# A change to a kernel

A Trainium2 kernel in raw Bass. Each change is traced through the code before it is run; then its result is given, and at the end why.

## The inputs

From the reference program:

~~~python
kernel_name = 'mk_gnn_ffn_d2_gnn_r64_843c2a'
~~~

The reference program's inputs, by name, type and shape:

~~~text
x: float32 [10000, 512]
src: int32 [5000]
dst: int32 [5000]
edge_attr_8: float32 [5000, 8]
L0_gnn_gamma: float32 [3, 512]
L0_gnn_beta: float32 [3, 512]
L0_gnn_W: float32 [3, 512, 512]
L0_gnn_b: float32 [3, 512]
L0_ffn_W_router: float32 [512, 32]
L0_ffn_b_router: float32 [32]
L0_ffn_W_up: float32 [8, 512, 1365]
L0_ffn_b_up: float32 [8, 1365]
L0_ffn_W_down: float32 [32, 1365, 512]
L0_ffn_b_down: float32 [32, 512]
L1_gnn_Wq: float32 [512, 512]
L1_gnn_bq: float32 [512]
L1_gnn_Wk: float32 [512, 512]
L1_gnn_bk: float32 [512]
L1_gnn_Wv: float32 [512, 512]
L1_gnn_bv: float32 [512]
L1_gnn_Wo: float32 [512, 512]
L1_gnn_bo: float32 [512]
L1_ffn_router_w: float32 [512, 8]
L1_ffn_w1: float32 [8, 512, 32]
L1_ffn_b1: float32 [8, 32]
L1_ffn_w2: float32 [8, 32, 512]
L1_ffn_b2: float32 [8, 512]
~~~

## The kernel

This version passes the check below. Parts that the changes do not touch are left out, as marked.

~~~python
from contextlib import ExitStack
import concourse.bass as bass
from concourse import mybir
F32 = mybir.dt.float32
BF16 = mybir.dt.bfloat16
I32 = mybir.dt.int32
U32 = mybir.dt.uint32
F32R = mybir.dt.float32r
ALU = mybir.AluOpType
ACT = mybir.ActivationFunctionType
AX = mybir.AxisListType
P = 128
# ... lines 13 to 24 left out
    def sb(self, name, shape, dt=F32):
        return self.stack.enter_context(self.nc.sbuf_tensor(f"{self.name}_{name}", shape, dt))
    def ps(self, name, shape, dt=F32):
        return self.stack.enter_context(self.nc.psum_tensor(f"{self.name}_{name}", shape, dt))
    def sem(self, name):
        self.used.append(self.nc.alloc_semaphore(f"{self.name}_{name}"))
        return self.used[-1]
    def sems(self, name, n):
        return [self.sem(f"{name}{i}") for i in range(n)]
    def block(self):
        return self.stack.enter_context(self.nc.Block())
class Chain:
    def __init__(self, eng, sem, per_tile=0):
        self.eng, self.sem, self.per_tile, self.base, self.n = eng, sem, per_tile, 0, 0
    def at(self, t):
        self.base, self.n = t * self.per_tile, 0
    def __call__(self, ins):
        self.go(ins)
        self.wait(self.n)
    def go(self, ins):
        self.n += 1
        ins.then_inc(self.sem, 1)
    def wait(self, n):
        self.eng.wait_ge(self.sem, self.base + n)
    def end(self):
        assert self.n == self.per_tile, (self.n, self.per_tile)
def tiles(eng, n, stages, ring=2):
    most = max(lag for lag, _ in stages)
    start = -(-(most + ring) // ring) * ring
    stop = start + max(0, (n - 1 - start) // ring) * ring
    def step(s, r):
        for lag, f in stages:
            if not isinstance(s, int) or 0 <= s - lag < n:
                f(s - lag, (r - lag) % ring)
    for s in range(start):
        step(s, s)
    if stop > start:
        with eng.Fori(start // ring, stop // ring) as i:
            for r in range(ring):
                step(i * ring + r, r)
    for s in range(max(start, stop), n + most):
        step(s, s)
def at_least(eng, sem, t, back, scale=1):
    if not isinstance(t, int) or t - back >= 0:
        eng.wait_ge(sem, (t - back + 1) * scale)
def landed(eng, sems, t, j, ring, back=0):
    if not isinstance(t, int) or t - back * ring >= 0:
        eng.wait_ge(sems[j], (t - j + (1 - back) * ring) * (16 // ring))
def landed_n(eng, sems, t, j, ring, n, back=0):
    if not isinstance(t, int) or t - back * ring >= 0:
        eng.wait_ge(sems[j], (t - j + (1 - back) * ring) * (16 * n // ring))
def pair_landed(eng, sems, t, j, n, back=0):
# ... lines 77 to 79 left out
def layer_norm(v, chain, x, st, mv, rows, waited):
    chain(v.bn_stats(st[0:rows, :], x))
    v.sem_inc(waited, 1)
    chain(v.bn_aggr(mv[0:rows, 0:2], st[0:rows, :]))
    chain(v.tensor_scalar(mv[0:rows, 2:3], mv[0:rows, 1:2], EPS, None, ALU.add))
# ... lines 85 to 87 left out
    g.ident = top.sb("ident", [P, P])
    g.ones = top.sb("ones", [P, P])
    g.onesb = top.sb("onesb", [P, P], BF16)
    g.before = top.sb("before", [P, P])
    g.upto = top.sb("upto", [P, P], BF16)
    g.after = top.sb("after", [P, P])
    g.count = top.sb("count", [P, P])
    g.pidx = top.sb("pidx", [P, 1])
    g.minus_half = top.sb("minus_half", [P, 64])
# ... lines 97 to 119 left out
def index_tables(nc, g, place, recD, recS, edge0, src, dst, attr):
    ET, EP, NH, PAD, ZERO, N = g.ET, g.EP, g.NH, g.PAD, g.ZERO, g.N
    E = src.shape[0]
    FULL = E // ET
# ... lines 124 to 141 left out
        pick = ph.sb("pick", [NH, 2, 2, P])
# ... lines 143 to 145 left out
        earlier = ph.sb("earlier", [P, ET, 2])
        place_f = ph.sb("place_f", [P, 2, ET])
        deg = ph.sb("deg", [P, 2, ET])
        norm = ph.sb("norm", [P, 2, ET])
        psH = ph.ps("psH", [P, 2, 512])
        psL = ph.ps("psL", [P, 4, 512])
        psN = ph.ps("psN", [P, 512])
        keyed, padded, loaded, hot, summed, counted, totals, firsts, based, turned = (
            ph.sem(n) for n in ("keyed", "padded", "loaded", "hot", "summed", "counted", "totals", "firsts", "based", "turned"))
        picked, looked, look_step, degrees, norms, setup = (
            ph.sem(n) for n in ("picked", "looked", "look_step", "degrees", "norms", "setup"))
# ... lines 157 to 249 left out
            def take(t, j):
                at_least(v, looked, t, 0)
                chain.at(t)
                at_least(v, look_step, t, 1, 5)
                chain.go(v.tensor_tensor(prod[:, 0:3, :], psL[:, j, 0:3 * P].rearrange("p (c l) -> p c l", l=P),
                                         is_lo[:, 0, t, :].unsqueeze(1).to_broadcast([P, 3, P]), ALU.mult))
                chain.go(v.tensor_tensor(prod[:, 3:5, :], psL[:, 2 + j, 0:2 * P].rearrange("p (c l) -> p c l", l=P),
                                         is_lo[:, 1, t, :].unsqueeze(1).to_broadcast([P, 2, P]), ALU.mult))
                for n in range(2):
                    chain.go(v.scalar_tensor_tensor(same[:, n, :],
                                                    row[:, n, :].rearrange("p (q t) -> p t q", t=ET)[:, t, :],
                                                    keyf[:, n, bass.ds(t, 1)], g.after[:, :], ALU.is_equal, ALU.mult,
                                                    accum_out=earlier[:, t, n:n + 1]))
                chain.wait(2)
                chain.go(v.tensor_reduce(look[:, t, :], prod[:, :, :], AX.X, ALU.add))
                chain.end()
# ... lines 266 to 287 left out
def gcn_tables(nc, g, top):
    ET, EP = g.ET, g.EP
# ... lines 290 to 300 left out
        parts = ph.sb("parts", [1, 2, EP], F32R)
        turned = ph.sb("turned", [ET, 2, P])
        psT = ph.ps("psT", [P, 512])
        loaded, transposed, copied, stored, rows, step_done, one, scanned, high, split, placed = (
            ph.sem(n) for n in ("loaded", "transposed", "copied", "stored", "rows", "step", "one", "scanned", "high",
                                "split", "placed"))
# ... lines 307 to 360 left out
    D, NT, ET, R = g.D, g.NT, g.ET, 8
    assert NT in (2 * ET - 1, 2 * ET)
    with Phase(nc, "stats") as ph:
        xt = ph.sb("xt", [P, R, D])
        xn = ph.sb("xn", [P, R, D])
        xsq = ph.sb("xsq", [P, R, D])
        st = ph.sb("st", [P, R, 6])
        mv = ph.sb("mv", [P, R, 3])
        rstd = ph.sb("rstd", [P, R])
# ... lines 370 to 374 left out
        loaded, stored = ph.sems("loaded", R), ph.sems("stored", R // 2)
        cleared, stat_step, rooted, normed, squared, summed, all_summed, headed, staged, waited = (
            ph.sem(n) for n in ("cleared", "stat_step", "rooted", "normed", "squared", "summed", "all_summed", "headed",
                                "staged", "waited"))
# ... lines 379 to 401 left out
            def norm(t, j):
                r = node_rows(g, t)
                at_least(v, rooted, t, 0)
                at_least(v, summed, t, R)
                v.tensor_scalar(xn[0:r, j, :], xt[0:r, j, :], mv[0:r, j, 0:1], rstd[0:r, j:j + 1],
                                ALU.subtract, ALU.mult).then_inc(normed, 1)
# ... lines 408 to 457 left out
    D, ET, N, R = g.D, g.ET, g.N, 4
    C = D // P
    with Phase(nc, f"gcn{layer}") as ph:
        wt = ph.sb("wt", [P, C, D])
# ... lines 462 to 468 left out
        bias = ph.sb("bias", [P, D])
# ... lines 470 to 476 left out
        idx = ph.sb("idx", [P, R, 1], I32)
        xt = ph.sb("xt", [P, R, D])
        xn = ph.sb("xn", [P, R, D]) if first else xt
        st = ph.sb("st", [P, R, 6])
        mv = ph.sb("mv", [P, R, 3])
        rstd = ph.sb("rstd", [P, R])
# ... lines 483 to 490 left out
        psS = ph.ps("psS", [P, 512])
# ... lines 492 to 494 left out
        landed_x, stored = ph.sems("gathered", R), ph.sems("stored", R)
        weights, summed, moments, rooted_c, scaled, projected_c, ready, prep, vrow = (
            ph.sem(n) for n in ("weights", "summed", "moments", "rooted_c", "scaled", "projected_c", "ready", "prep", "vrow"))
        staged, stat_step, rooted, normed, aggregated, carried, wstaged, projected, rectified, differed, squared, \
            added = (ph.sem(n) for n in ("staged", "stat_step", "rooted", "normed", "aggregated", "carried", "wstaged",
                                              "projected", "rectified", "differed", "squared", "added"))
        high, low, vparts, w_high = ph.sem("high"), ph.sem("low"), ph.sem("vparts"), ph.sem("w_high")
        zeroed, zero_stored, waited = ph.sem("zeroed"), ph.sem("zero_stored"), ph.sem("waited")
# ... lines 503 to 660 left out
            def norm(s, j):
                at_least(v, rooted, s, 0)
                at_least(v, aggregated, s, R)
                v.tensor_scalar(xn[:, j, :], xt[:, j, :], mv[:, j, 0:1], rstd[:, j:j + 1],
                                ALU.subtract, ALU.mult).then_inc(normed, 1)
# ... lines 666 to 686 left out
def route(nc, g, x, W_router, b_router, probs):
    D, NT, N, R = g.D, g.NT, g.N, 4
    C = D // P
    X = W_router.shape[1]
    TT = probs.shape[1]
# ... lines 692 to 694 left out
        idx = ph.sb("idx", [P, R, 1], I32)
        xt = ph.sb("xt", [P, R, D])
        gt = ph.sb("gt", [P, R, D])
        xn = ph.sb("xn", [P, R, D])
        xT = ph.sb("xT", [P, R, D])
        st = ph.sb("st", [P, R, 6])
        mv = ph.sb("mv", [P, R, 3])
        rstd = ph.sb("rstd", [P, R])
        most = ph.sb("most", [P, TT])
        whole = ph.sb("whole", [P, TT])
        psT = ph.ps("psT", [P, 2, 512])
        psR = ph.ps("psR", [P, 2, 512])
        loaded, gathered, stored, nstored = (ph.sems(n, R) for n in ("loaded", "gathered", "stored", "nstored"))
        weights, staged, mixed, stat_step, rooted, normed, turned, copied, routed, taken, waited = (
            ph.sem(n) for n in ("weights", "staged", "mixed", "stat_step", "rooted", "normed", "turned", "copied",
                                "routed", "taken", "waited"))
# ... lines 711 to 766 left out
            def copy(t, j):
                r = node_rows(g, t)
                at_least(act, normed, t, 0)
                act.dma_start(g.xn[bass.ds(t * P, r), :], xn[0:r, j, :]).then_inc(nstored[j], 16)
                at_least(act, turned, t, 0)
                at_least(act, routed, t, R)
                act.copy(xT[:, j, :], psT[:, j % 2, :]).then_inc(copied, 1)
# ... lines 774 to 781 left out
            def mix(t, j):
                landed(v, loaded, t, j, R)
                landed(v, gathered, t, j, R)
                at_least(v, rooted, t, R)
                v.tensor_tensor(xt[:, j, :], xt[:, j, :], gt[:, j, :], ALU.add).then_inc(mixed, 1)
                at_least(v, mixed, t, 0)
                chain.at(t)
                layer_norm(v, chain, xt[:, j, :], st[:, j, :], mv[:, j, :], P, waited)
                chain.end()
            def norm(t, j):
                at_least(v, rooted, t, 0)
                at_least(v, turned, t, R)
                landed(v, nstored, t, j, R, 1)
                v.tensor_scalar(xn[:, j, :], xt[:, j, :], mv[:, j, 0:1], rstd[:, j:j + 1],
                                ALU.subtract, ALU.mult).then_inc(normed, 1)
            def take(t, j):
                at_least(v, routed, t, 0)
                if isinstance(t, int) and t == 0:
                    v.wait_ge(weights, 32)
                v.tensor_tensor(probs[:, t, :], psR[:, j % 2, 0:X], br[:, :], ALU.add).then_inc(taken, 1)
# ... lines 802 to 813 left out
def choose(nc, g, probs, K, upto_tile, in_tile):
    TT, X = probs.shape[1], probs.shape[2]
    Q = P // X
    J = TT // Q
# ... lines 818 to 820 left out
    with Phase(nc, "choose") as ph:
        turned = ph.sb("turned", [P, J, P])
        count = ph.sb("count", [P, 1])
# ... lines 824 to 830 left out
        both = ph.sb("both", [P, 2])
# ... lines 832 to 835 left out
        rank = ph.sb("rank", [P, TT, X])
# ... lines 837 to 843 left out
        summed, summed_sb, prefixed, marked, marks_pe, marks_sb, stored, final = (
# ... lines 845 to 965 left out
def slot_rows(nc, g, K, upto_tile, in_tile, tile_of, rest, row):
    X, TT = upto_tile.shape[1], upto_tile.shape[2]
    Q = tile_of.shape[1]
    S = K // Q
    with Phase(nc, "slots") as ph:
# ... lines 971 to 975 left out
        begun, found_step = ph.sem("begun"), ph.sem("found_step")
        block = ph.block()
        @block.gpsimd
        def _(pool):
            begin = Chain(pool, begun)
# ... lines 981 to 995 left out
def experts(nc, g, K, tile_of, rest, row, W_up, b_up, W_down, b_down):
    D, R, Q, X = g.D, 4, tile_of.shape[1], tile_of.shape[2]
    C = D // P
    GR = X // W_up.shape[0]
    F = W_up.shape[2]
    S = K // Q
    M = -(-F // P)
    FULL = F // P
# ... lines 1004 to 1014 left out
    with Phase(nc, "experts") as ph:
# ... lines 1016 to 1034 left out
        hid = ph.sb("hid", [P, 4, K])
        hid_hi = ph.sb("hid_hi", [P, M, K], F32R)
        hid_lo = ph.sb("hid_lo", [P, M, K], F32R)
        psT = ph.ps("psT", [P, 2, 512])
        psU = ph.ps("psU", [P, U, 512])
        psO = ph.ps("psO", [P, Q, 512])
# ... lines 1041 to 1043 left out
        staged, located, turned, x_high, x_low, up_high, up_low, dn_high, dn_low, upped, activated = (
            ph.sem(n) for n in ("staged", "located", "turned", "x_high", "x_low", "up_high", "up_low", "dn_high",
                                "dn_low", "upped", "activated"))
        hid_low, downed, out_step, waited = (ph.sem(n) for n in ("hid_low", "downed", "out_step", "waited"))
        block = ph.block()
        @block.sync
        def _(sp):
# ... lines 1051 to 1056 left out
            def load(e, j):
# ... lines 1058 to 1064 left out
                for k in range(B):
# ... lines 1066 to 1068 left out
                    whole = [m for m in batch[k] if m < FULL]
# ... lines 1070 to 1109 left out
        def _(pe):
            def turn(e, j, q):
# ... lines 1112 to 1153 left out
        def _(act):
# ... lines 1155 to 1172 left out
            def activate(e, j):
                for m in range(M):
# ... lines 1175 to 1180 left out
                    act.activation(hid_hi[0:width[m], m, :], psU[0:width[m], m % U, 0:K], ACT.Silu,
                                   bias=bup[0:width[m], bass.ds(e // GR, 1), m])
                    act.activation(hid[0:width[m], n, :], psU[0:width[m], m % U, 0:K], ACT.Silu,
                                   bias=bup[0:width[m], bass.ds(e // GR, 1), m]).then_inc(activated, 1)
# ... lines 1185 to 1241 left out
def attention_scores(nc, g, H, Wqkv, bqkv, score, value):
    D, ET = g.D, g.ET
    C, R, DK = D // P, 2, g.D // H
    with Phase(nc, "score") as ph:
# ... lines 1246 to 1249 left out
        bias = ph.sb("bias", [P, 3, D])
        idx = ph.sb("idx", [P, R, 2], I32)
        xt = ph.sb("xt", [P, R, 2, D])
        xn = ph.sb("xn", [P, R, 2, D])
        x_hi = ph.sb("x_hi", [P, R, 2, D], F32R)
        x_lo = ph.sb("x_lo", [P, R, 2, D], F32R)
        st = ph.sb("st", [P, R, 2, 6])
        mv = ph.sb("mv", [P, R, 2, 2])
        ve = ph.sb("ve", [P, R, 2])
        rstd = ph.sb("rstd", [P, R, 2])
# ... lines 1260 to 1262 left out
        psT = ph.ps("psT", [P, 2, 512])
        psP = ph.ps("psP", [P, 6, 512])
        gathered = ph.sems("gathered", R)
        weights, staged, stat_step, rooted, normed, turned, high, low, projected, score_step, waited = (
            ph.sem(n) for n in ("weights", "staged", "stat_step", "rooted", "normed", "turned", "high", "low",
                                "projected", "score_step", "waited"))
# ... lines 1269 to 1282 left out
        def _(pool):
            pool.wait_ge(edges, 16)
            def gather(t, j):
# ... lines 1286 to 1294 left out
            def root(t, j):
# ... lines 1296 to 1300 left out
        def _(pe):
# ... lines 1302 to 1304 left out
            def turn(t, j):
# ... lines 1306 to 1326 left out
        def _(act):
# ... lines 1328 to 1332 left out
            def heighten(t, j):
                at_least(act, projected, t, 2, 3)
                at_least(act, turned, t, 0, 2)
                act.copy(x_hi[:, j, :, :], psT[:, :, :]).then_inc(high, 1)
            tiles(act, ET, [(0, heighten)], R)
        @block.vector
        def _(v):
            v.wait_ge(weights, 96)
            v.wait_ge(edges, 16)
            for n in range(3):
                v.wait_ge(w_high, n + 1)
                ins = v.tensor_tensor(w_lo[:, n, :, :], raw[:, n * C:(n + 1) * C, :], w_hi[:, n, :, :], ALU.subtract)
# ... lines 1345 to 1347 left out
            def stats(t, j):
# ... lines 1349 to 1353 left out
                for n in range(2):
                    v.sem_inc(waited, 1)
# ... lines 1356 to 1358 left out
            def norm(t, j):
                at_least(v, rooted, t, 0)
                at_least(v, turned, t, R, 2)
                for n in range(2):
                    ins = v.tensor_scalar(xn[:, j, n, :], xt[:, j, n, :], mv[:, j, n, 0:1], rstd[:, j, n:n + 1],
                                          ALU.subtract, ALU.mult)
                ins.then_inc(normed, 1)
            def lower(t, j):
                at_least(v, high, t, 0)
                v.tensor_tensor(x_lo[:, j, :, :], psT[:, :, :], x_hi[:, j, :, :], ALU.subtract).then_inc(low, 1)
            def take(t, j):
                scores.at(t)
                if isinstance(t, int) and t == 0:
                    v.wait_ge(w_low, 1)
                v.wait_ge(projected, 3 * t + 1)
                scores(v.tensor_tensor(q[:, :], psP[:, j * 3, :], bias[:, 0, :], ALU.add))
                v.wait_ge(projected, 3 * t + 2)
                scores(v.tensor_tensor(k[:, :], psP[:, j * 3 + 1, :], bias[:, 1, :], ALU.add))
                scores(v.tensor_tensor(q[:, :], q[:, :], k[:, :], ALU.mult))
                scores(v.tensor_reduce(dots[:, :], q[:, :].rearrange("p (h d) -> p h d", h=H), AX.X, ALU.add))
                scores(v.tensor_scalar(dots[:, :], dots[:, :], float(DK) ** -0.5, None, ALU.mult))
                scores(v.tensor_tensor(score[:, t, :], dots[:, :], g.edgeS[:, t, 4:12], ALU.add))
                v.wait_ge(projected, 3 * t + 3)
                scores(v.tensor_tensor(value[:, t, :], psP[:, j * 3 + 2, :], bias[:, 2, :], ALU.add))
                scores.end()
            tiles(v, ET, [(4, take), (2, lower), (1, norm), (0, stats)], R)
def attention_weights(nc, g, H, score):
    ET, EP = g.ET, g.EP
    G = 4
    BIG = 1e30
    with Phase(nc, "weigh") as ph:
# ... lines 1390 to 1395 left out
        psT = ph.ps("psT", [P, 2, 512])
        psB = ph.ps("psB", [P, 2, 512])
        inverse = ph.sb("inverse", [P, ET * H])
        turned, copied, shifted, raised, step_done, totalled, back, keys = (
            ph.sem(n) for n in ("turned", "copied", "shifted", "raised", "step", "totalled", "back", "keys"))
# ... lines 1401 to 1403 left out
        def _(sp):
            sp.dma_start(key[:, :], g.rowsS.partition_broadcast(H)).then_inc(keys, 16)
        @block.tensor
        def _(pe):
            for k in range(ET // G):
                if k >= 2:
                    pe.wait_ge(copied, k - 1)
                for m in range(G):
                    mm = pe.transpose(psT[0:H, k % 2, m * P:(m + 1) * P], score[:, k * G + m, :], g.ident[:, :])
                mm.then_inc(turned, 1)
# ... lines 1414 to 1419 left out
        def _(act):
            for k in range(ET // G):
                act.wait_ge(turned, k + 1)
                act.copy(a[:, k * 512:(k + 1) * 512], psT[0:H, k % 2, :]).then_inc(copied, 1)
# ... lines 1424 to 1426 left out
        def _(v):
# ... lines 1428 to 1431 left out
            step(v.tensor_tensor(goes_on[:, 1:EP], key[:, 1:EP], key[:, 0:EP - 1], ALU.is_equal))
            step(v.tensor_scalar(bar[:, 0:EP], goes_on[:, :], -1.0, BIG, ALU.add, ALU.mult))
            before, behind = bar[:, 0:EP], bar[:, 1:EP + 1]
            v.wait_ge(copied, ET // G)
            step(v.tensor_tensor_scan(b[:, :], before, a[:, :], -BIG, ALU.add, ALU.max))
            step(v.tensor_tensor_scan(c[:, ::-1], behind[:, ::-1], b[:, ::-1], -BIG, ALU.add, ALU.max))
            step(v.tensor_tensor(a[:, :], a[:, :], c[:, :], ALU.subtract))
            v.sem_inc(shifted, 1)
# ... lines 1440 to 1442 left out
            v.sem_inc(totalled, 1)
# ... lines 1444 to 1446 left out
def attention_rows(nc, g, H, Wo, bo, weight, value):
    D, ET, R = g.D, g.ET, 4
    C = D // P
    with Phase(nc, "mixv") as ph:
        wt = ph.sb("wt", [P, C, D])
# ... lines 1452 to 1456 left out
        bias = ph.sb("bias", [P, D])
# ... lines 1458 to 1465 left out
        stored = ph.sems("stored", R)
        weights, zeroed, zero_stored, weighted, aggregated, carried, projected, biased = (
            ph.sem(n) for n in ("weights", "zeroed", "zero_stored", "weighted", "aggregated", "carried", "projected",
                                "biased"))
        keys, linked, high, low, w_high, w_low = (
            ph.sem(n) for n in ("keys", "linked", "high", "low", "w_high", "w_low"))
# ... lines 1472 to 1475 left out
        def _(sp):
            sp.dma_start(wt[:, :, :], Wo.rearrange("(c p) n -> p c n", p=P)).then_inc(weights, 16)
            sp.dma_start(bias[:, :], bo.partition_broadcast(P)).then_inc(weights, 16)
            sp.dma_start(key[:, 0:ET, :].rearrange("p t l -> p (t l)"), g.rowsS.partition_broadcast(P)).then_inc(keys, 16)
            sp.wait_ge(weights, 32)
            sp.dma_start(g.attn[g.ZERO:g.ZERO + 1, :], bias[0:1, :]).then_inc(zero_stored, 16)
            def store(s, j):
                at_least(sp, biased, s, 0)
                sp.dma_start(g.attn[bass.ds(tile(s) * P, P), :], row[:, j, :]).then_inc(stored[j], 16)
            tiles(sp, ET, [(0, store)], R)
            for j in range(R):
                sp.wait_ge(stored[j], 16 * (ET // R))
# ... lines 1488 to 1492 left out
        def _(pe):
# ... lines 1494 to 1500 left out
            def project(s, j):
                if isinstance(s, int) and s == 0:
# ... lines 1503 to 1512 left out
        def _(act):
            act.wait_ge(weights, 32)
            act.copy(w_hi[:, :, :], wt[:, :, :]).then_inc(w_high, 1)
            def heighten(s, j):
                at_least(act, carried, s, 0, C)
                at_least(act, projected, s, R)
                act.copy(agg_hi[:, j, :, :], agg[:, j, :, :]).then_inc(high, 1)
            tiles(act, ET, [(0, heighten)], R)
        @block.vector
        def _(v):
# ... lines 1523 to 1525 left out
            v.wait_ge(weights, 32)
            v.wait_ge(w_high, 1)
            v.tensor_tensor(w_lo[:, :, :], wt[:, :, :], w_hi[:, :, :], ALU.subtract).then_inc(w_low, 1)
            v.wait_ge(keys, 16)
            def weigh(s, j):
                at_least(v, aggregated, s, R)
                v.tensor_scalar(same[:, j, :], key[:, tile(s), :], g.edgeS[:, tile(s), 0:1], None, ALU.is_equal)
                v.tensor_tensor(wv[:, j, :].rearrange("p (h d) -> p h d", h=H),
                                value[:, tile(s), :].rearrange("p (h d) -> p h d", h=H),
                                weight[:, tile(s), :].unsqueeze(2).to_broadcast([P, H, D // H]), ALU.mult)\
                    .then_inc(weighted, 1)
            def compare(s, j):
                at_least(v, carried, s, R, C)
                v.tensor_scalar(link[:, j, :], key[:, tile(s), :], key[:, tile(s) + 1, 0:1], None, ALU.is_equal)\
                    .then_inc(linked, 1)
            def carry(s, j):
                at_least(v, aggregated, s, 0)
                at_least(v, carried, s, 1, C)
                at_least(v, linked, s, 0)
                at_least(v, low, s, R)
                for h in range(C):
                    of = zero[:, 0:1] if isinstance(s, int) and s == 0 else agg[:, (j - 1) % R, h, 0:1]
                    v.scalar_tensor_tensor(agg[:, j, h, :], link[:, j, :], of, psA[:, j, h * P:(h + 1) * P],
                                           ALU.mult, ALU.add).then_inc(carried, 1)
            def lower(s, j):
                at_least(v, high, s, 0)
                v.tensor_tensor(agg_lo[:, j, :, :], agg[:, j, :, :], agg_hi[:, j, :, :], ALU.subtract).then_inc(low, 1)
            def add_bias(s, j):
                at_least(v, projected, s, 0)
                landed(v, stored, s, j, R, 1)
# ... lines 1556 to 1567 stand in the diff
        w2t = ph.sb("w2t", [P, HC, D])
# ... lines 1569 to 1623 stand in the diff
                sp.dma_start(xt[0:r, j, :], g.x[bass.ds(t * P, r), :]).then_inc(loaded[j], 16)
# ... lines 1625 to 1656 stand in the diff
            def turn(t, j):
# ... lines 1658 to 1779 stand in the diff
    E = src.shape[0]
    g.EP = -(-E // P) * P
    g.ET = g.EP // P
    g.NT = -(-g.N // P)
    g.NH = g.NT + 1
    g.PAD = g.NH * P - 1
    g.ZERO = g.EP
    def scratch(name, shape):
        return nc.dram_tensor(name, shape, F32, kind="Internal").ap()
    g.recD = scratch("recD", [g.EP + 1, 4])
    g.recS = scratch("recS", [g.EP + 1, 12])
    g.rowsD = scratch("rowsD", [2, g.EP])
    g.rowsS = scratch("rowsS", [g.EP])
    g.attn = scratch("attn", [g.EP + 1, g.D])
    g.conv = [scratch(f"conv{n}", [g.EP + 1, g.D]) for n in range(3)]
    g.x = scratch("x1", [g.N, g.D])
    g.xn = scratch("xn", [g.N, g.D])
    g.marks = scratch("marks", [-(-g.NT // 16) * 16 * 32, 2, P])
    with Phase(nc, "all") as top:
        constants(nc, g, top)
        g.node_row = top.sb("node_row", [P, 2, g.NH], I32)
        with Phase(nc, "gnn0") as mid:
            total = mid.sb("total", [P, g.D])
            square = mid.sb("square", [P, g.D])
            with Phase(nc, "records") as sub:
                place = sub.sb("place", [P, 2, g.ET], I32)
# ... lines 1806 to 1815 left out
        X = w["L0_ffn_W_router"].shape[1]
        Q = P // X
        TT = -(-g.NT // (4 * Q)) * 4 * Q
        K = g.N // X
        with Phase(nc, "ffn0") as mid:
            parts = -(-K // P)
            tile_of, rest, row = (mid.sb(n, [P, parts, X]) for n in ("tile_of", "rest", "row"))
# ... lines 1823 to 1838 left out
        cap = -(-g.N * 5 // 16)
        cap = max(1, min(-(-cap // 128) * 128, g.N))
        top_two(nc, g, out, w["L1_ffn_router_w"], w["L1_ffn_w1"], w["L1_ffn_b1"], w["L1_ffn_w2"], w["L1_ffn_b2"], cap)
# ... lines 1842 to 1859 left out
~~~

## The check

Each version is built for the chip and then run in the instruction-level simulator with its race detector on. The run must end, and the outputs must be finite and agree with the reference within bounds. A version can fail by a data race, a semaphore race, a deadlock, NaN or inf, wrong values, a read of memory that it has not written, or a refusal by the build. The simulator fills memory that was never written with NaN and refuses most reads of bytes that still belong to an earlier tile.

## Change 1, to the kernel above

~~~diff
--- before.py
+++ after.py
@@ -1556,12 +1556,13 @@
                 v.tensor_tensor(row[:, j, :], psZ[:, j % 2, :], bias[:, :], ALU.add).then_inc(biased, 1)
             tiles(v, ET, [(5, lower), (6, add_bias), (3, carry), (1, compare), (0, weigh)], R)
 def top_two(nc, g, out, router_w, w1, b1, w2, b2, cap):
-    D, NT, N, R = g.D, g.NT, g.N, 8
+    D, NT, N, R, S = g.D, g.NT, g.N, 16, 4
     C = D // P
     X, F = w1.shape[0], w1.shape[2]
     HID = X * F
     A = HID + X
     HC = HID // P
+    K3 = 3 * X
     assert HC * P == HID and X == 8
     with Phase(nc, "two") as ph:
         wt = ph.sb("wt", [P, C, A])
@@ -1569,55 +1570,62 @@
         w2_hi = ph.sb("w2_hi", [P, HC, D], F32R)
         w2_lo = ph.sb("w2_lo", [P, HC, D], F32R)
         b2t = ph.sb("b2t", [X, D])
-        b1t = ph.sb("b1t", [P, HID])
-        idx = ph.sb("idx", [P, R, 1], I32)
+        b2_hi = ph.sb("b2_hi", [X, D], F32R)
+        b2_lo = ph.sb("b2_lo", [X, D], F32R)
+        b2x = ph.sb("b2x", [K3, D], F32R)
+        b1row = ph.sb("b1row", [1, HID])
+        b1rest = ph.sb("b1rest", [1, HID])
+        b1parts = ph.sb("b1parts", [1, 3, A], BF16)
+        b1x = ph.sb("b1x", [3, A], BF16)
+        afterb = ph.sb("afterb", [P, P], BF16)
+        idx = ph.sb("idx", [P, S, 1], I32)
         xt = ph.sb("xt", [P, R, D])
-        gt = ph.sb("gt", [P, R, D])
-        xn = ph.sb("xn", [P, R, D])
-        xT = ph.sb("xT", [P, R, D])
-        st = ph.sb("st", [P, R, 6])
-        mv = ph.sb("mv", [P, R, 3])
-        rstd = ph.sb("rstd", [P, R])
-        pre = ph.sb("pre", [P, R, HID])
-        hid = ph.sb("hid", [P, R, HID])
-        scaled = ph.sb("scaled", [P, R, A])
-        h_hi = ph.sb("h_hi", [P, R, HC, P], F32R)
-        h_lo = ph.sb("h_lo", [P, R, HC, P], F32R)
-        weightT = ph.sb("weightT", [X, R, P])
-        top8 = ph.sb("top8", [P, R, 8])
-        at8 = ph.sb("at8", [P, R, 8], U32)
-        gap = ph.sb("gap", [P, R, 1])
-        th = ph.sb("th", [P, R, 1])
-        picked = ph.sb("picked", [P, R, 2, X])
-        more = ph.sb("more", [P, R, X])
-        chosen = ph.sb("chosen", [P, R, X], BF16)
-        before = ph.sb("before", [P, R, X], BF16)
-        share = ph.sb("share", [P, R, X])
-        res = ph.sb("res", [P, R, D])
+        xn = ph.sb("xn", [P, S, D])
+        xT = ph.sb("xT", [P, S, D])
+        st = ph.sb("st", [P, S, 6])
+        mv = ph.sb("mv", [P, S, 3])
+        rstd = ph.sb("rstd", [P, S])
+        shift = ph.sb("shift", [P, S])
+        hid = ph.sb("hid", [P, S, HID])
+        scaled = ph.sb("scaled", [P, S, HID + K3])
+        h_hi = ph.sb("h_hi", [P, S, HC, P], F32R)
+        h_lo = ph.sb("h_lo", [P, S, HC, P], F32R)
+        weightT = ph.sb("weightT", [K3, S, P], F32R)
+        top8 = ph.sb("top8", [P, S, 8])
+        at8 = ph.sb("at8", [P, S, 8], U32)
+        gap = ph.sb("gap", [P, S, 1])
+        th = ph.sb("th", [P, S, 1])
+        picked = ph.sb("picked", [P, S, 2, X])
+        more = ph.sb("more", [P, S, X])
+        chosen = ph.sb("chosen", [P, S, X], BF16)
+        share = ph.sb("share", [P, S, X])
+        weight = ph.sb("weight", [P, S, X])
+        res = ph.sb("res", [P, S, D])
         psT = ph.ps("psT", [P, 2, 512])
         psH = ph.ps("psH", [P, 2, 512])
         psR = ph.ps("psR", [P, 512])
         psS = ph.ps("psS", [P, 512])
         psO = ph.ps("psO", [P, 2, 512])
-        loaded, gathered, stored = (ph.sems(n, R) for n in ("loaded", "gathered", "stored"))
-        weights, staged, mixed, stat_step, rooted, normed, turned, copied, hidden, pick_step, bent, curved, ranked = (
-            ph.sem(n) for n in ("weights", "staged", "mixed", "stat_step", "rooted", "normed", "turned", "copied",
+        loaded, gathered = (ph.sems(n, R) for n in ("loaded", "gathered"))
+        stored = ph.sems("stored", S)
+        weights, staged, stat_step, rooted, normed, turned, copied, hidden, pick_step, bent, curved, ranked = (
+            ph.sem(n) for n in ("weights", "staged", "stat_step", "rooted", "normed", "turned", "copied",
                                 "hidden", "pick_step", "bent", "curved", "ranked"))
-        scale_step, scaled_turned, scaled_low, scaled_copied, combined, taken, finished, waited, begun, halved = (
-            ph.sem(n) for n in ("scale_step", "scaled_turned", "scaled_low", "scaled_copied", "combined", "taken", "finished",
-                                "waited", "begun", "halved"))
+        scale_step, scaled_turned, scaled_low, scaled_copied, combined, finished, waited, begun, parts, placed, halved, weight_low, prepared = (
+            ph.sem(n) for n in ("scale_step", "scaled_turned", "scaled_low", "scaled_copied", "combined", "finished",
+                                "waited", "begun", "parts", "placed", "halved", "weight_low", "prepared"))
         block = ph.block()
-        PICK, SCALE = 8, 3
+        PICK, SCALE = 6, 5
         @block.sync
         def _(sp):
+            sp.dma_start(b1row[:, :], b1.rearrange("e f -> (e f)").rearrange("(o n) -> o n", o=1)).then_inc(weights, 16)
+            sp.dma_start(b2t[:, :], b2).then_inc(weights, 16)
+            sp.dma_start(w2t[:, :, :], w2.rearrange("e f h -> (e f) h").rearrange("(k p) h -> p k h", p=P))\
+                .then_inc(weights, 16)
             for c in range(C):
                 sp.dma_start(wt[:, c, 0:HID].rearrange("p (e f) -> p e f", f=F),
                              w1[:, c * P:(c + 1) * P, :].rearrange("e p f -> p e f")).then_inc(weights, 16)
             sp.dma_start(wt[:, :, HID:A], router_w.rearrange("(c p) e -> p c e", p=P)).then_inc(weights, 16)
-            sp.dma_start(w2t[:, :, :], w2.rearrange("e f h -> (e f) h").rearrange("(k p) h -> p k h", p=P))\
-                .then_inc(weights, 16)
-            sp.dma_start(b2t[:, :], b2).then_inc(weights, 16)
-            sp.dma_start(b1t[:, :], b1.rearrange("e f -> (e f)").partition_broadcast(P)).then_inc(weights, 16)
             def load(t, j):
                 r = node_rows(g, t)
                 at_least(sp, finished, t, R)
@@ -1625,32 +1633,30 @@
             def store(t, j):
                 r = node_rows(g, t)
                 at_least(sp, finished, t, 0)
-                sp.dma_start(out[bass.ds(t * P, r), :], res[0:r, j, :]).then_inc(stored[j], 16)
-            tiles(sp, NT, [(8, store), (0, load)], R)
-            for j in range(R):
-                sp.wait_ge(stored[j], 16 * len(range(j, NT, R)))
+                sp.dma_start(out[bass.ds(t * P, r), :], res[0:r, j % S, :]).then_inc(stored[j % S], 16)
+            tiles(sp, NT, [(16, store), (0, load)], R)
+            for j in range(S):
+                sp.wait_ge(stored[j], 16 * len(range(j, NT, S)))
         @block.gpsimd
         def _(pool):
             def gather(t, j):
-                at_least(pool, mixed, t, R)
-                landed(pool, gathered, t, j, R, 1)
-                pool.tensor_copy(idx[:, j, :], g.node_row[:, 0, bass.ds(t, 1)]).then_inc(staged, 1)
+                landed(pool, loaded, t, j, R)
+                at_least(pool, staged, t, S)
+                pool.tensor_copy(idx[:, j % S, :], g.node_row[:, 0, bass.ds(t, 1)]).then_inc(staged, 1)
                 at_least(pool, staged, t, 0)
                 pool.sem_inc(waited, 1)
-                pool.indirect_dma_start(gt[:, j, :], None, g.attn,
-                                        bass.IndirectOffsetOnAxis(ap=idx[:, j, :], axis=0)).then_inc(gathered[j], 16)
-            def mix(t, j):
-                landed(pool, loaded, t, j, R)
-                landed(pool, gathered, t, j, R)
-                pool.tensor_tensor(xt[:, j, :], xt[:, j, :], gt[:, j, :], ALU.add).then_inc(mixed, 1)
+                pool.indirect_dma_start(xt[:, j, :], None, g.attn,
+                                        bass.IndirectOffsetOnAxis(ap=idx[:, j % S, :], axis=0),
+                                        compute_op=ALU.add).then_inc(gathered[j], 16)
             def root(t, j):
                 at_least(pool, stat_step, t, 0, 3)
-                at_least(pool, normed, t, R)
-                pool.tensor_tensor(rstd[:, j:j + 1], mv[:, j, 2:3], g.minus_half[:, 0:1], ALU.pow).then_inc(rooted, 1)
-            def finish(t, j):
-                at_least(pool, taken, t, 0)
-                pool.tensor_tensor(res[:, j, :], res[:, j, :], xt[:, j, :], ALU.add).then_inc(finished, 1)
-            tiles(pool, NT, [(8, finish), (2, root), (0, gather), (1, mix)], R)
+                at_least(pool, normed, t, S)
+                pool.tensor_tensor(rstd[:, j % S:j % S + 1], mv[:, j % S, 2:3], g.minus_half[:, 0:1], ALU.pow)\
+                    .then_inc(rooted, 1)
+                pool.wait_ge(rooted, t * 2 + 1)
+                pool.tensor_scalar(shift[:, j % S:j % S + 1], mv[:, j % S, 0:1], -1.0, rstd[:, j % S:j % S + 1],
+                                   ALU.mult, ALU.mult).then_inc(rooted, 1)
+            tiles(pool, NT, [(4, root), (0, gather)], R)
         @block.tensor
         def _(pe):
             pe.wait_ge(weights, 16 * (C + 4))
@@ -1658,122 +1664,153 @@
                 at_least(pe, normed, t, 0)
                 at_least(pe, copied, t, 2)
                 for c in range(C):
-                    mm = pe.transpose(psT[:, j % 2, c * P:(c + 1) * P], xn[:, j, c * P:(c + 1) * P], g.ident[:, :])
+                    mm = pe.transpose(psT[:, j % 2, c * P:(c + 1) * P], xn[:, j % S, c * P:(c + 1) * P], g.ident[:, :])
                 mm.then_inc(turned, 1)
             def hide(t, j):
                 at_least(pe, copied, t, 0)
                 at_least(pe, pick_step, t, 2, PICK)
+                at_least(pe, curved, t, 2)
+                if isinstance(t, int) and t == 0:
+                    pe.wait_ge(placed, 64)
                 for c in range(C):
-                    mm = pe.matmul(psH[:, j % 2, 0:A], xT[:, j, c * P:(c + 1) * P], wt[:, c, :],
-                                   start=(c == 0), stop=(c == C - 1))
-                mm.then_inc(hidden, 1)
+                    pe.matmul(psH[:, j % 2, 0:A], xT[:, j % S, c * P:(c + 1) * P], wt[:, c, :],
+                              start=(c == 0), stop=False)
+                pe.matmul(psH[:, j % 2, 0:A], g.onesb[0:3, :], b1x[:, :], start=False, stop=True).then_inc(hidden, 1)
             def rank(t, j):
                 at_least(pe, pick_step, t, 0, PICK)
                 at_least(pe, scale_step, t, 1, SCALE)
-                pe.matmul(psR[:, 0:X], g.upto[:, :], chosen[:, j, :], start=True, stop=False)
-                pe.matmul(psR[:, 0:X], g.onesb[:, :], before[:, j, :], start=False, stop=True).then_inc(ranked, 1)
+                first = isinstance(t, int) and t == 0
+                if first:
+                    pe.wait_ge(begun, 1)
+                else:
+                    pe.matmul(psR[:, 0:X], afterb[:, :], chosen[:, (j - 1) % S, :], start=False, stop=False,
+                              skip_group_check=True)
+                pe.matmul(psR[:, 0:X], g.upto[:, :], chosen[:, j % S, :], start=first, stop=True,
+                          skip_group_check=True).then_inc(ranked, 1)
             def turn_scaled(t, j):
                 at_least(pe, scale_step, t, 0, SCALE)
+                at_least(pe, weight_low, t, 0)
                 at_least(pe, scaled_copied, t, 1)
                 at_least(pe, scaled_low, t, 1)
                 for c in range(HC):
-                    pe.transpose(psS[:, c * P:(c + 1) * P], scaled[:, j, c * P:(c + 1) * P], g.ident[:, :])
-                pe.transpose(psS[0:X, HC * P:(HC + 1) * P], scaled[:, j, HID:A], g.ident[:, :]).then_inc(scaled_turned, 1)
+                    pe.transpose(psS[:, c * P:(c + 1) * P], scaled[:, j % S, c * P:(c + 1) * P], g.ident[:, :])
+                pe.transpose(psS[0:K3, HC * P:(HC + 1) * P], scaled[:, j % S, HID:HID + K3], g.ident[:, :])\
+                    .then_inc(scaled_turned, 1)
             def combine(t, j):
                 at_least(pe, scaled_copied, t, 0)
-                at_least(pe, taken, t, 2)
+                at_least(pe, finished, t, 2)
+                at_least(pe, scaled_low, t, 0)
                 if isinstance(t, int) and t == 0:
-                    pe.wait_ge(halved, 2)
-                at_least(pe, scaled_low, t, 0)
+                    pe.wait_ge(halved, 1)
                 for c in range(HC):
-                    pe.matmul(psO[:, j % 2, :], h_hi[:, j, c, :], w2_hi[:, c, :], start=(c == 0), stop=False)
-                    pe.matmul(psO[:, j % 2, :], h_hi[:, j, c, :], w2_lo[:, c, :], start=False, stop=False)
-                    pe.matmul(psO[:, j % 2, :], h_lo[:, j, c, :], w2_hi[:, c, :], start=False, stop=False)
-                pe.matmul(psO[:, j % 2, :], weightT[:, j, :], b2t[:, :], start=False, stop=True).then_inc(combined, 1)
-            tiles(pe, NT, [(4, combine), (3, turn_scaled), (2, rank), (1, hide), (0, turn)], R)
+                    pe.matmul(psO[:, j % 2, :], h_hi[:, j % S, c, :], w2_hi[:, c, :], start=(c == 0), stop=False)
+                    pe.matmul(psO[:, j % 2, :], h_hi[:, j % S, c, :], w2_lo[:, c, :], start=False, stop=False)
+                    pe.matmul(psO[:, j % 2, :], h_lo[:, j % S, c, :], w2_hi[:, c, :], start=False, stop=False)
+                pe.matmul(psO[:, j % 2, :], weightT[:, j % S, :], b2x[:, :], start=False, stop=True).then_inc(combined, 1)
+            tiles(pe, NT, [(10, combine), (6, rank), (4, hide), (2, turn), (8, turn_scaled)], R)
         @block.scalar
         def _(act):
+            act.wait_ge(parts, 2)
+            act.dma_start(b1x[:, :], b1parts[:, :, :]).then_inc(placed, 16)
+            for k, part in enumerate((b2_hi, b2_hi, b2_lo)):
+                act.dma_start(b2x[k * X:(k + 1) * X, :].bitcast(F32), part[:, :].bitcast(F32)).then_inc(placed, 16)
+            def norm(t, j):
+                at_least(act, rooted, t, 0, 2)
+                at_least(act, turned, t, S)
+                act.activation(xn[:, j % S, :], xt[:, j, :], ACT.Identity, bias=shift[:, j % S:j % S + 1],
+                               scale=rstd[:, j % S:j % S + 1]).then_inc(normed, 1)
             def copy(t, j):
                 at_least(act, turned, t, 0)
-                at_least(act, hidden, t, R)
-                act.copy(xT[:, j, :], psT[:, j % 2, :]).then_inc(copied, 1)
+                at_least(act, hidden, t, S)
+                act.copy(xT[:, j % S, :], psT[:, j % 2, :]).then_inc(copied, 1)
+            def curve(t, j):
+                at_least(act, hidden, t, 0)
+                at_least(act, scale_step, t, S, SCALE)
+                act.activation(hid[:, j % S, :], psH[:, j % 2, 0:HID], ACT.Gelu_apprx_tanh).then_inc(curved, 1)
             def bend(t, j):
-                act.wait_ge(pick_step, t * PICK + 3)
-                act.activation(th[:, j, :], gap[:, j, :], ACT.Tanh, scale=0.5).then_inc(bent, 1)
-                at_least(act, scale_step, t, R, SCALE)
-                act.activation(hid[:, j, :], pre[:, j, :], ACT.Gelu_apprx_tanh).then_inc(curved, 1)
+                at_least(act, pick_step, t, 0, PICK)
+                at_least(act, scale_step, t, S, SCALE)
+                act.activation(th[:, j % S, :], gap[:, j % S, :], ACT.Tanh, scale=0.5).then_inc(bent, 1)
             def copy_scaled(t, j):
                 at_least(act, scaled_turned, t, 0)
-                at_least(act, combined, t, R)
-                act.copy(h_hi[:, j, :, :].rearrange("p c l -> p (c l)"), psS[:, 0:HC * P])
-                act.copy(weightT[:, j, :], psS[0:X, HC * P:(HC + 1) * P]).then_inc(scaled_copied, 1)
-            def take(t, j):
-                at_least(act, combined, t, 0)
-                landed(act, stored, t, j, R, 1)
-                act.copy(res[:, j, :], psO[:, j % 2, :]).then_inc(taken, 1)
-            tiles(act, NT, [(5, take), (3, copy_scaled), (1, bend), (0, copy)], R)
+                at_least(act, combined, t, S)
+                act.copy(h_hi[:, j % S, :, :].rearrange("p c l -> p (c l)"), psS[:, 0:HC * P])
+                act.copy(weightT[:, j % S, :], psS[0:K3, HC * P:(HC + 1) * P]).then_inc(scaled_copied, 1)
+            tiles(act, NT, [(9, copy_scaled), (6, bend), (5, curve), (3, copy), (1, norm)], R)
         @block.vector
         def _(v):
-            begin = Chain(v, begun)
-            begin(v.memset(before[:, 0, :], 0.0))
+            v.tensor_copy(afterb[:, :], g.after[:, :]).then_inc(begun, 1)
+            prep = Chain(v, prepared)
+            prep(v.memset(b1parts[:, :, :], 0.0))
             v.wait_ge(weights, 16 * (C + 4))
-            begin(v.tensor_scalar(w2_hi[:, :, :], w2t[:, :, :], 0.5, None, ALU.mult))
+            prep(v.tensor_copy(b1parts[:, 0, 0:HID], b1row[:, :]))
+            prep(v.tensor_tensor(b1rest[:, :], b1row[:, :], b1parts[:, 0, 0:HID], ALU.subtract))
+            prep(v.tensor_copy(b1parts[:, 1, 0:HID], b1rest[:, :]))
+            prep(v.tensor_tensor(b1parts[:, 2, 0:HID], b1rest[:, :], b1parts[:, 1, 0:HID], ALU.subtract))
+            v.sem_inc(parts, 1)
+            prep(v.tensor_scalar(b2_hi[:, :], b2t[:, :], 0.5, None, ALU.mult))
+            prep(v.scalar_tensor_tensor(b2_lo[:, :], b2t[:, :], 0.5, b2_hi[:, :], ALU.mult, ALU.subtract))
+            v.sem_inc(parts, 1)
+            prep(v.tensor_scalar(w2_hi[:, :, :], w2t[:, :, :], 0.5, None, ALU.mult))
             v.scalar_tensor_tensor(w2_lo[:, :, :], w2t[:, :, :], 0.5, w2_hi[:, :, :], ALU.mult, ALU.subtract)\
                 .then_inc(halved, 1)
-            v.tensor_scalar(b2t[:, :], b2t[:, :], 0.5, None, ALU.mult).then_inc(halved, 1)
             chain = Chain(v, stat_step, 3)
             picks = Chain(v, pick_step, PICK)
             scales = Chain(v, scale_step, SCALE)
             def stats(t, j):
-                at_least(v, rooted, t, R)
-                at_least(v, mixed, t, 0)
+                landed(v, gathered, t, j, R)
+                at_least(v, rooted, t, S, 2)
                 chain.at(t)
-                layer_norm(v, chain, xt[:, j, :], st[:, j, :], mv[:, j, :], P, waited)
+                layer_norm(v, chain, xt[:, j, :], st[:, j % S, :], mv[:, j % S, :], P, waited)
                 chain.end()
-            def norm(t, j):
-                at_least(v, rooted, t, 0)
-                at_least(v, turned, t, R)
-                v.tensor_scalar(xn[:, j, :], xt[:, j, :], mv[:, j, 0:1], rstd[:, j:j + 1],
-                                ALU.subtract, ALU.mult).then_inc(normed, 1)
             def pick(t, j):
                 at_least(v, hidden, t, 0)
-                at_least(v, curved, t, R)
-                at_least(v, ranked, t, 3)
+                at_least(v, bent, t, S)
+                at_least(v, ranked, t, S - 1)
                 v.sem_inc(waited, 1)
                 picks.at(t)
+                k = j % S
                 logit = psH[:, j % 2, HID:A]
-                picks.go(v.max(top8[:, j, :], logit))
-                picks.go(v.tensor_tensor(pre[:, j, :], psH[:, j % 2, 0:HID], b1t[:, :], ALU.add))
-                picks.wait(1)
-                picks.go(v.tensor_tensor(gap[:, j, :], top8[:, j, 0:1], top8[:, j, 1:2], ALU.subtract))
-                picks(v.max_index(at8[:, j, :], top8[:, j, :], logit))
-                picks(v.tensor_tensor(picked[:, j, :, :], g.count[:, 0:X].unsqueeze(1).to_broadcast([P, 2, X]),
-                                      at8[:, j, 0:2].unsqueeze(2).to_broadcast([P, 2, X]), ALU.is_equal))
-                picks.go(v.tensor_tensor(chosen[:, j, :], picked[:, j, 0, :], picked[:, j, 1, :], ALU.add))
-                picks.go(v.tensor_tensor(more[:, j, :], picked[:, j, 0, :], picked[:, j, 1, :], ALU.subtract))
-                picks.wait(6)
-                picks(v.tensor_tensor(before[:, (j + 1) % R, :], before[:, j, :], chosen[:, j, :], ALU.add))
+                picks(v.max(top8[:, k, :], logit))
+                picks.go(v.tensor_tensor(gap[:, k, :], top8[:, k, 0:1], top8[:, k, 1:2], ALU.subtract))
+                picks(v.max_index(at8[:, k, :], top8[:, k, :], logit))
+                picks(v.tensor_tensor(picked[:, k, :, :], g.count[:, 0:X].unsqueeze(1).to_broadcast([P, 2, X]),
+                                      at8[:, k, 0:2].unsqueeze(2).to_broadcast([P, 2, X]), ALU.is_equal))
+                picks.go(v.tensor_tensor(chosen[:, k, :], picked[:, k, 0, :], picked[:, k, 1, :], ALU.add))
+                picks.go(v.tensor_tensor(more[:, k, :], picked[:, k, 0, :], picked[:, k, 1, :], ALU.subtract))
                 picks.end()
             def scale(t, j):
                 at_least(v, bent, t, 0)
-                at_least(v, scaled_turned, t, R)
+                at_least(v, pick_step, t, 0, PICK)
+                at_least(v, scaled_turned, t, S)
                 scales.at(t)
-                scales(v.scalar_tensor_tensor(share[:, j, :], more[:, j, :], th[:, j, :], chosen[:, j, :],
+                k = j % S
+                scales(v.scalar_tensor_tensor(share[:, k, :], more[:, k, :], th[:, k, :], chosen[:, k, :],
                                               ALU.mult, ALU.add))
                 at_least(v, ranked, t, 0)
                 at_least(v, curved, t, 0)
-                scales(v.scalar_tensor_tensor(scaled[:, j, HID:A], psR[:, 0:X], float(cap), share[:, j, :],
+                scales(v.scalar_tensor_tensor(weight[:, k, :], psR[:, 0:X], float(cap), share[:, k, :],
                                               ALU.is_le, ALU.mult))
-                scales(v.tensor_tensor(scaled[:, j, 0:HID].rearrange("p (e f) -> p e f", f=F),
-                                       hid[:, j, :].rearrange("p (e f) -> p e f", f=F),
-                                       scaled[:, j, HID:A].unsqueeze(2).to_broadcast([P, X, F]), ALU.mult))
+                whole = scaled[:, k, HID:HID + X]
+                scales.go(v.tensor_copy(scaled[:, k, HID:HID + X].bitcast(F32R), weight[:, k, :]))
+                scales.go(v.tensor_copy(scaled[:, k, HID + 2 * X:HID + K3].bitcast(F32R), weight[:, k, :]))
+                scales.go(v.tensor_tensor(scaled[:, k, 0:HID].rearrange("p (e f) -> p e f", f=F),
+                                          hid[:, k, :].rearrange("p (e f) -> p e f", f=F),
+                                          weight[:, k, :].unsqueeze(2).to_broadcast([P, X, F]), ALU.mult))
                 scales.end()
+                v.wait_ge(scale_step, t * SCALE + 3)
+                v.tensor_tensor(scaled[:, k, HID + X:HID + 2 * X], weight[:, k, :], whole, ALU.subtract)\
+                    .then_inc(weight_low, 1)
             def lower(t, j):
                 at_least(v, scaled_copied, t, 0)
-                at_least(v, combined, t, R)
-                v.tensor_tensor(h_lo[:, j, :, :].rearrange("p c l -> p (c l)"), psS[:, 0:HC * P],
-                                h_hi[:, j, :, :].rearrange("p c l -> p (c l)"), ALU.subtract).then_inc(scaled_low, 1)
-            tiles(v, NT, [(5, lower), (4, scale), (3, pick), (1, norm), (0, stats)], R)
+                at_least(v, combined, t, S)
+                v.tensor_tensor(h_lo[:, j % S, :, :].rearrange("p c l -> p (c l)"), psS[:, 0:HC * P],
+                                h_hi[:, j % S, :, :].rearrange("p c l -> p (c l)"), ALU.subtract).then_inc(scaled_low, 1)
+            def finish(t, j):
+                at_least(v, combined, t, 0)
+                landed(v, stored, t, j % S, S, 1)
+                v.tensor_tensor(res[:, j % S, :], psO[:, j % 2, :], xt[:, j, :], ALU.add).then_inc(finished, 1)
+            tiles(v, NT, [(11, finish), (7, scale), (9, lower), (5, pick), (0, stats)], R)
 def program(nc, x, src, dst, edge_attr_8, out, **w):
     g = Shared()
     g.N, g.D = x.shape
~~~

### Trace

1. The hunks, in order, all inside `top_two`.
- Header: `R` goes from 8 to 16; `S = 4` and `K3 = 24` are new.
- Buffers: `xt` keeps `R` slots and the rest take `S`. New are `b2_hi`, `b2_lo`, `b2x`, `b1row`, `b1rest`, `b1parts`, `b1x`, `afterb`, `shift`, `weight`. Removed are `gt`, `pre`, `before`, `b1t`. `weightT` becomes F32R `[24,S,P]`. New semaphores are `parts`, `placed`, `weight_low`, `prepared`; `PICK, SCALE = 6, 5`.
- Sync: the weight loads are reordered; the store uses `res[j % S]` and `stored[j % S]` at lag 16.
- Pool: the gather accumulates into `xt`; `mix` and `finish` go; `root` also writes `shift`, two increments per tile.
- PE: a bias matmul into `psH`, a running count in `psR`, a 24-row transpose into `psS`, the `b2x` matmul, new lags.
- Scalar: four DMAs on `placed`; `norm` and `curve` are new; `take` goes.
- Vector: the prep chain; `pick` and `scale` are rewritten; `finish` is new.

2. Counts. `weights` gets `b1row`, `b2t`, `w2t`, C pieces and the router: C+4 DMAs, matching `16 * (C + 4)`. `placed` gets 1+3 DMAs = 64, and `hide` waits for 64. `pick` issues max, gap, max_index, picked, chosen and more, which is 6. `scale` counts 2+3 = 5. `rooted` gains 2 per tile, and both waiters use scale 2.

3. Do the lags close a cycle? Sync at step s issues store(s-16), which waits `finished >= s-15`, then load(s), which waits `at_least(sp, finished, t, R)`, the same value. On vector, `finish(t)` waits `landed(v, stored, t, j % S, S, 1)`, that is `stored[j%4] >= (t - j%4)*4`. For t=4 this is 16, the store of tile 0; for t=20 it is 80, five stores. Store(0) stands at sync step 16, after load(15), which has no wait. finish(4) stands at vector step 15, after stats(14). In general finish(t) needs store(t-4) at sync step t+12. What precedes it there needs finish(t-5) and finish(t-4), both earlier on vector. Vector before finish(t) needs stats(t+10), hence load(t+10), which waits on finish(t-6). No cycle runs through sync.

4. The compute chain, checked by step number.
- stats(t) at vector step t needs `rooted` of t-4, at pool step t, which needs normed(t-8), at scalar step t-7.
- Pool gather(t) follows root(t-4), which needs stats(t-4).
- Scalar norm(t) needs root(t), which needs gather(t+3) before it and so load(t+3).
- norm(t) sits at scalar step t+1, root(t) at pool step t+4. Pool step t+4 needs stats(t), which follows pick(t-5) on vector. That needs hide(t-5) at PE step t-1 and so copy(t-5) at scalar step t-2, which is earlier.
- stats(t) needs root(t-4) and gather(t); gather(t) needs no later vector work.
- PE step s: combine(s-10) needs copy_scaled at scalar step s-1, lower at vector step s-1 and finish(s-12) at vector step s-1. rank(s-6) needs pick and scale(s-7); scale(s-7) is vector step s, needing rank(s-7) from PE step s-1, bend(s-7) from scalar step s-1, and finish(s-11), which needs combine at PE step s-1.
- Scalar copy_scaled(s-9) needs turn_scaled at the end of PE step s-1.
Followed on, each of these chains leads back to an earlier step, so no deadlock shows.

5. `xt` slot reuse. load(t) waits on finish(t-16), the last reader. Its `finished` follows norm(t-16) through normed, turned and so on to combined. The accumulating gather waits `landed(pool, loaded, t, j, R)` = `(t-j+16)*1`: 16 for t=0, 32 for t=16. The Trainium skill, "DMA: Bandwidth & Descriptors", says an accumulating DMA must wait for the earlier DMA's semaphore and must issue from GpSimd; both hold. On the last tile only rows `0:r` are loaded, and the other rows hold the slot's earlier data when NT > 16. The lines for `node_rows` are left out.

6. `idx` slot reuse. Writer: `pool.tensor_copy(idx[:, j % S, :], ...)`. Reader: the indirect DMA of the same tile, which completes on `gathered[j]`. The old wait `landed(pool, gathered, t, j, R, 1)` is replaced by `at_least(pool, staged, t, S)`, which only says that copy(t-4) finished. Does gather(4) overwrite slot 0 while DMA(0) may still read it? Run the pool loop, `[(4, root), (0, gather)]`. At step 4, root(0) comes first and waits `stat_step >= 3`, the end of stats(0). stats(0) began with `landed(v, gathered, 0, 0, R)`, which is `gathered[0] >= 16`. So the pool sequencer passes root(t-4)'s wait, and with it the completion of DMA(t-4), before it issues copy(t). At step 20, root(16) needs stats(16) and `gathered[0] >= 32`, and tile 20 reuses tile 16's slot. The stage order closes it.

7. `root`. `shift` reads `rstd` after `pool.wait_ge(rooted, t * 2 + 1)`. Both are overwritten after normed(t-4). `mv` slot reuse waits on both increments of root(t-4).

8. PSUM banks. `psH[j%2]` is read by scalar `curve(t)` at `0:HID` and by vector `pick(t)` at `HID:A`. Before the change only vector read this bank. `curve` waits `at_least(act, hidden, t, 0)` and `scale_step` of t-4. `pick` waits `hidden` of t, `bent` of t-4 and `ranked` of t-3. Neither waits for the other.
- On scalar, curve(t) at step t+5 follows bend(t-1), which needs pick(t-1) only. bend(t), which waits on pick(t), comes after curve(t).
- On vector, pick(t) follows scale(t-2), which needs curved(t-2) only.
Both become ready on the same `hidden` increment, over all 128 partitions of one 512-column bank. The Trainium skill, "PSUM — Partial Sum Buffer", states that a ScalarE read with a VectorE read of one bank × quadrant raises `PSUM_COLLISION`, even on disjoint columns. Tile 0 already has the pair unordered: curve(0) against `v.max(top8, logit)` and `max_index`.

9. The other banks. In `psS`, lower(t) waits on scaled_copied(t), and turn_scaled waits on both readers of t-1. In `psO`, combine waits finished(t-2). In `psR`, rank(t) waits for all five counted steps of scale(t-1). `psH` rewrites wait on pick and curve of t-2. All are ordered.

10. Same-engine neighbours.
- `chosen` and `more` are read by `scale` after `at_least(v, pick_step, t, 0, PICK)`.
- `whole` is read after `scale_step >= 5t+3`.
- `w2_hi` precedes `w2_lo` through `prep`.
- `chosen[(j-1)%S]` is read by rank(t) and rewritten by pick(t+3), which waits `ranked >= t+1`.
- `weight[k]` is last read under `weight_low`, which turn_scaled(t) waits for, and scale(t+4) waits on that.

11. Values and legality. `psR` accumulates `after·chosen(t-1) + upto·chosen(t)`, a correct running count if `after` complements `upto`; the lines that fill them are left out. `scaled` now holds F32R writes through a bitcast, read as F32 by the transpose. `b2x` is filled by F32-bitcast DMAs and read as F32R. The Trainium skill does not say that either is refused. `b1x` takes three bf16 rows from a one-partition source, with router columns zeroed by the memset.

12. Weighing. Counts, slots and progress close. The one open fault is step 8: two engines read one PSUM bank with nothing ordering them, from the first tile and on every tile. A build refusal over the F32R operands would come earlier but is not shown by any printed line. The forecast is a PSUM bank conflict on `psH` between `curve` and `pick`.

Verdict before the run: it fails with a data race (chance of passing: 27 in 100).

### Result

The version failed with a data race.

~~~text
PsumBankConflict: PSUM bank conflict (core 0): DVE READ(two_psH) and the earlier Activation READ(two_psH) both use PSUM bank 2, partitions 0-31, and nothing orders them: the earlier instruction is Activation instruction #1899 and engine DVE is only synchronized with Activation instructions through #1895.
Prior Instruction I-23370 : ACT Activation wait:S[two_hidden]>=1 out=[dt.float32@two_hid_set:[[1024, 128], [1, 256]]] in=[dt.float32@two_psH_set:[[1024, 128], [1, 256]], 0, 1, 0] func=ActivationFunctionType.Gelu_apprx_tanh  update:S[two_curved]++1
Current Instruction I-24572 : DVE Max out=[dt.float32@two_top8_set:[[32, 128], [1, 8]]] in=[dt.float32@two_psH_set+256:[[1024, 128], [1, 8]]]  update:S[two_pick_step]++1
~~~

## Trying a fix

Step 8 found this fault. Bank 2 is `two_psH`, tile 0: Activation #1899 is `curve`, waiting only `two_hidden` >= 1, and the DVE Max at `two_psH+256` is `pick`'s `v.max`. `pick` must first wait for `curved` of its own tile, which covers `max_index` too.

~~~diff
--- before.py
+++ after.py
@@ -1767,4 +1767,5 @@
                 at_least(v, hidden, t, 0)
                 at_least(v, bent, t, S)
+                at_least(v, curved, t, 0)
                 at_least(v, ranked, t, S - 1)
                 v.sem_inc(waited, 1)
~~~

The wait puts both DVE reads of `psH` after `curve` of the same tile, and `hide` already orders the reuse two tiles later. `curve(t)` at scalar step t+5 needs `pick(t-1)`, `scale(t-4)` and `hide(t)`, none of which needs `pick(t)`, so no cycle closes. No count or space changes. The remaining risk is a fault hidden until now: the accumulating gather on unwritten rows of the last tile, or the F32R operands. Chance of passing: 82 in 100.

The patched version passed the check.

The pass confirms that ordering `curve` before `pick` of the same tile removes the conflict and closes no cycle; the patched version was not run on a chip. The patch cures the fault and gives up only that overlap. "`pick` must first wait" is too strong: `curve` could instead wait for `pick_step` at `t * PICK + 3`. The forecast's doubt about unwritten rows rested on left-out lines.

## Why change 1 failed

The rule comes from the Trainium skill, "PSUM — Partial Sum Buffer": two engines may not access one bank × quadrant at once, reads against reads and disjoint columns included. Before the change the vector add into `pre` kept every read of `psH` on one engine.

On a chip the run would go wrong whenever the reads overlap: that page reports status 1004 and wrong data for colliding readers.

The trace in hindsight. Step 8 decided it, and it holds: it listed the waits of `curve` and `pick` and found that neither waits for the other.

Step 2 counts only the two waiters on other engines, and step 7 covers the third, `pool.wait_ge(rooted, t * 2 + 1)`.

Steps 5 and 11 rested on left-out lines (`node_rows`, and those that fill `after` and `upto`). The build accepted the F32R operands, and the patched version keeps them, the `idx` ordering of step 6 and the `psR` count unchanged, which settles those doubts for the simulator and the checked inputs.

To carry over. When a read or a write of a PSUM tile moves to another engine, list every engine that touches the same bank in the same 32-partition quadrant and find the wait or the chain of waits that orders each pair. Disjoint columns and read-only access do not exempt ScalarE against VectorE.
